# A change to a kernel

A Trainium2 kernel in raw Bass. Each change is traced through the code before it is run; then its result is given, and at the end why.

## The inputs

From the reference program:

~~~python
kernel_name = 'mk_macaron_d2_jaxref_r8_8a0c21'
~~~

The reference program's inputs, by name, type and shape:

~~~text
L0_attn_x: float32 [2, 512, 256]
L0_attn_Wa: float32 [256, 256]
L0_attn_Wx: float32 [256, 256]
L0_attn_ba: float32 [256]
L0_attn_bx: float32 [256]
L0_attn_Lam: float32 [256]
L0_ffn_gate_w: float32 [32, 256]
L0_ffn_bias_corr: float32 [32]
L0_ffn_up_w: float32 [32, 128, 256]
L0_ffn_down_w: float32 [32, 256, 128]
L0_ffn_shared_up_w: float32 [512, 256]
L0_ffn_shared_down_w: float32 [256, 512]
L1_attn_W_qkv: float32 [256, 768]
L1_attn_b_qkv: float32 [768]
L1_attn_W_out: float32 [256, 256]
L1_attn_b_out: float32 [256]
L1_ffn_wq_gate: int32 [704, 256]
L1_ffn_s_gate: float32 [704]
L1_ffn_wq_up: int32 [704, 256]
L1_ffn_s_up: float32 [704]
L1_ffn_wq_down: int32 [256, 704]
L1_ffn_s_down: float32 [256]
~~~

## The kernel

This version passes the check below. Parts that the changes do not touch are left out, as marked.

~~~python
from contextlib import ExitStack
import numpy as np
import concourse.bass as bass
from concourse import mybir
F32 = mybir.dt.float32
F16 = mybir.dt.float16
BF16 = mybir.dt.bfloat16
I32 = mybir.dt.int32
F32R = mybir.dt.float32r
ALU = mybir.AluOpType
ACT = mybir.ActivationFunctionType
AX = mybir.AxisListType
P = 128
D = 256
KD = D // P
T = 1024
NT = T // P
SEQ = 512
NB = T // SEQ
TH = NT // NB
# ... lines 21 to 43 left out
HID = 704
HID_TILES = [128, 128, 112, 112, 112, 112]
HID_AT = [sum(HID_TILES[:i]) for i in range(len(HID_TILES))]
NHID = len(HID_TILES)
ZERO_POINT = 128.0
MOE, RECUR, QFFN, ATTN = "moe", "recur", "qffn", "attn"
STAGES = [MOE, RECUR, MOE, QFFN, ATTN, QFFN]
LAST = len(STAGES)
# ... lines 52 to 62 left out
    def mark(self, name, *which, by=1):
        self.total[name] = self.total.get(name, 0) + by
        self.values[(name, *which)] = self.total[name]
        return self.sem(name), by
    def at(self, name, *which):
        return self.sem(name), self.values.get((name, *which), 1)
def build(nc, a, counts):
    with ExitStack() as ctx:
        counts.start(lambda name: ctx.enter_context(nc.semaphore(name)))
        mark, at = counts.mark, counts.at
        def mark16(name, *which):
            return mark(name, *which, by=16)
        def sb(name, shape, dt=F32):
            return ctx.enter_context(nc.sbuf_tensor(name, shape, dt))
        x = sb("x", [P, NT, D])
        xn = sb("xn", [P, NT, D])
        xnT = sb("xnT", [P, KD, T])
# ... lines 80 to 82 left out
        def pool_sb(name, shape):
            return pools.enter_context(nc.sbuf_tensor(name, shape, F32))
        big = pool_sb("big", [P, 2, 8192])
        xt = pool_sb("xt", [P, 8192])
        rt = pool_sb("rt", [P, 4096])
        rg = pool_sb("rg", [P, 6144])
# ... lines 89 to 94 left out
        sdown_w = gs[:, 64 + KD * HS:64 + KD * HS + MS * D].rearrange("p (m d) -> p m d", m=MS)
        q_in = big[:, 0, :].bitcast(I32)
        wqkv = rt[:, 0:KD * 3 * D].rearrange("p (k h) -> p k h", k=KD)
        wout = rt[:, KD * 3 * D:KD * 4 * D].rearrange("p (k h) -> p k h", k=KD)
        pools.close()
# ... lines 100 to 107 stand in the diff
                 for i, n in enumerate((16384, 8192, 4096, 6144, 4480, 2304))]
        qg_w = qw[:, 0:KD * HID].rearrange("p (k h) -> p k h", k=KD)
        qu_w = qw[:, KD * HID:2 * KD * HID].rearrange("p (k h) -> p k h", k=KD)
        qd_w = qw[:, 2 * KD * HID:2 * KD * HID + NHID * D].rearrange("p (m d) -> p m d", m=NHID)
        ident = sb("ident", [P, P])
# ... lines 113 to 132 left out
        sgu_half = sb("sgu_half", [P, NHID])
# ... lines 134 to 169 left out
        is_b = xt[:, 4096:4608].bitcast(F16).rearrange("p (j b e) -> p j b e", j=NT, b=SLOT_B)
        inv = xt[:, 4608:4736].rearrange("p (u e) -> p u e", e=EQ)
        inv_sum = xt[:, 4736:4768]
        ksel = xt[:, 5120:6144].rearrange("p (j k e) -> p j k e", j=NT, k=TOPK)
        xeT = [xt[:, q * 1024:(q + 1) * 1024].rearrange("p (k e b a) -> p k e b a", k=KD, e=EQ, b=SLOT_B)
               for q in range(NQ)]
        picked = xt[:, :].rearrange("p (j k d) -> p j k d", j=NT, k=TOPK)
        RING_XE = 8
        xe = rg[:, 0:2048].rearrange("p (r d) -> p r d", r=RING_XE)
        relu_e = rg[:, 2048:3072].rearrange("p (r c) -> p r c", r=2)
        hid_e = rg[:, 3072:4096].rearrange("p (r c) -> p r c", r=2)
        ye = rg[:, 4096:6144].rearrange("p (r e d) -> p r e d", r=2, e=4)
        relu_s = sb("relu_s", [P, 2, SEQ])
        hid_s = sh[:, 0:MS * T].rearrange("p (m t) -> p m t", m=MS)
        decay = rg[:, 0:2048].rearrange("p (m t) -> p m t", m=KD)
# ... lines 185 to 192 stand in the diff
        MAX_UNITS = [(3, 0, 2), (3, 2, 2), (2, 0, 2), (2, 2, 2), (1, 0, 4), (0, 0, 4)]
        NMU = len(MAX_UNITS)
        Q, K = 0, 1
# ... lines 196 to 198 left out
        parts = [xt[:, i * 3072:(i + 1) * 3072].bitcast(BF16)
# ... lines 200 to 211 left out
        ctx_n = xn
# ... lines 213 to 215 left out
        smax_dram = nc.dram_tensor("smax_dram", [NG, 3 * HG, SEQ], BF16).ap()
        ps = ctx.enter_context(nc.psum_tensor("ps", [P, 8, 512], F32))
# ... lines 218 to 225 left out
        def max_view(u, qt):
            two = ps[:, 2 * (u % 2):2 * (u % 2) + 2, :]
            if qt == 2:
                return two[:, :, 0:3 * P]
            if qt == 0:
# ... lines 231 to 236 stand in the diff
        PLACE = {(hh, kt): (c, col) for c, piece in enumerate(PIECES) for hh, kt, col in piece}
        DVE_LOWS = 2
        def hid_lo(n, u):
            return "hid_lo_dve" if n == 3 and u < DVE_LOWS else "hid_lo"
        block = ctx.enter_context(nc.Block())
        @block.sync
        def _(sp):
            for j in range(NT):
                sp.dma_start(x[:, j, :], x_v[:, j, :]).then_inc(*mark16(f"x_in{j}"))
            sp.dma_start(bias_corr[:], a["bias_corr"].partition_broadcast(P)).then_inc(*mark16("bias_in"))
            sp.dma_start(gate_w, a["gate"]).then_inc(*mark16("gate_in"))
            sp.dma_start(sup_w, a["sup"]).then_inc(*mark16("sup_in"))
            sp.dma_start(sdown_w, a["sdown"]).then_inc(*mark16("sdown_in"))
            for q in range(4):
                sp.dma_start(up_w[:, :, 8 * q:8 * q + 8, :], a["up"][:, :, 8 * q:8 * q + 8, :])\
                    .then_inc(*mark16(f"up_in{q}"))
                sp.dma_start(down_w[:, 8 * q:8 * q + 8, :], a["down"][:, 8 * q:8 * q + 8, :])\
                    .then_inc(*mark16(f"down_in{q}"))
            for i, name in enumerate(("ba", "bx", "lam")):
                sp.dma_start(rec_in[:, i, :], a[name]).then_inc(*mark16("rec_in"))
            sp.dma_start(wa[:], a["wa"]).then_inc(*mark16("wa_in"))
            sp.dma_start(wx[:], a["wx"]).then_inc(*mark16("wx_in"))
            for w, name in ((v_bias, "bv"), (out_bias, "bout"), (sd_row, "s_down")):
                sp.dma_start(w[:], a[name].partition_broadcast(P)).then_inc(*mark16("rows_in"))
            for i, name in enumerate(("bq", "bk")):
                sp.dma_start(qk_bias[:, i, :], a[name]).then_inc(*mark16("qkb_in"))
            for m, (r0, n) in enumerate(zip(HID_AT, HID_TILES)):
                sp.dma_start(sg_col[0:n, m:m + 1], a["s_gate"][r0:r0 + n, :]).then_inc(*mark16("scol_in"))
                sp.dma_start(su_col[0:n, m:m + 1], a["s_up"][r0:r0 + n, :]).then_inc(*mark16("scol_in"))
            def expert_stores(n):
                f = moe_at[n]
                xn_rows = xn_dram[f].rearrange("(j p) d -> p j d", p=P)
                for h in range(NB):
                    sp.wait_ge(*at("xn", n, TH * h + TH - 1))
                    sp.dma_start(xn_rows[:, TH * h:TH * h + TH, :], xn[:, TH * h:TH * h + TH, :])\
                        .then_inc(*mark16(f"xn_out{h}", n))
                ye_rows = ye_dram[f].rearrange("(e c) d -> c e d", c=CAP)
                for g in range(E // 4):
                    sp.wait_ge(*at("ye", n, g, 1))
                    sp.dma_start(ye_rows[:, 4 * g:4 * g + 4, :], ye[:, g % 2, :, :])\
                        .then_inc(*mark16(f"ye_out{g % 2}", n, g))
# ... lines 278 to 280 left out
            sp.dma_start(q_in[:, 0:KD * HID].rearrange("p (k h) -> p k h", k=KD), a["wq_gate"])\
                .then_inc(*mark16("qg_in"))
            sp.dma_start(q_in[:, KD * HID:2 * KD * HID].rearrange("p (k h) -> p k h", k=KD), a["wq_up"])\
                .then_inc(*mark16("qu_in"))
            for m, (r0, w) in enumerate(zip(HID_AT, HID_TILES)):
                c = 2 * KD * HID + m * D
                sp.dma_start(q_in[0:w, c:c + D], a["wq_down"][r0:r0 + w, :]).then_inc(*mark16("qd_in"))
# ... lines 288 to 294 stand in the diff
                for i in (Q, K):
                    sp.wait_ge(*at("qk_parts", 2 * c + i))
                    dst = part_dram[i, :, heads, :, tok].rearrange("s h r t -> (h r) s t")
                    sp.dma_start(dst, parts[i][:, m, :, tok]).then_inc(*mark16(f"part_out{c}{i}"))
                for i in (Q, K):
                    sp.wait_ge(*at(f"part_out{c}{i}"))
                    if c == 0:
                        sp.wait_ge(*at("x", 4, NT - 1))
                    for s, which in enumerate(SLOTS[i]):
# ... lines 304 to 316 stand in the diff
            sp.wait_ge(*at("out"))
        @block.gpsimd
        def _(pool):
            g = nc.gpsimd
            def triangle(dst, cmp, mult, step, fill):
                g.affine_select(out=dst, in_=dst, compare_op=cmp, fill=fill, base=0,
                                pattern=[[step, P]], channel_multiplier=mult).then_inc(*mark("const"))
            g.memset(ident[:], 0.0).then_inc(*mark("cleared"))
# ... lines 325 to 332 left out
            g.affine_select(out=identb[:], in_=identb[:], compare_op=ALU.not_equal, fill=1.0, base=0,
                            pattern=[[-1, P]], channel_multiplier=1).then_inc(*mark("const", "ident"))
# ... lines 335 to 337 left out
            g.iota(own_int[:], pattern=[[-1, EQ]], base=0, channel_multiplier=1).then_inc(*mark("own_int"))
# ... lines 339 to 346 left out
            def rstd_half(n, h):
                pool.wait_ge(*at("veps", n, h))
                g.tensor_tensor(rstd[:, TH * h:TH * h + TH], veps[:, TH * h:TH * h + TH], minus_half[:],
                                ALU.pow).then_inc(*mark("rstd", n, h))
# ... lines 351 to 357 left out
            def gathers(n):
# ... lines 359 to 361 left out
                for u in range(NQ * SLOT_B):
# ... lines 363 to 368 left out
                    elif n == 2:
                        pool.wait_ge(*at("state", NB * KD - 1))
                    g.indirect_dma_start(xe[:, u % RING_XE, :], None, xn_dram[f][:, :],
                                         bass.IndirectOffsetOnAxis(ap=from_token[:, u:u + 1], axis=0))\
                        .then_inc(*mark16(f"xe{u % RING_XE}", n, u))
# ... lines 374 to 377 left out
                for j in range(NT):
                    for k in range(TOPK):
                        i = j * TOPK + k
                        g.indirect_dma_start(picked[:, j, k, :], None, ye_dram[f][:, :],
                                             bass.IndirectOffsetOnAxis(ap=ye_row[:, i:i + 1], axis=0))\
                            .then_inc(*mark16(f"picked{j}", n))
                    if j == TH:
                        rstd_half(n + 1, 0)
            def q_low(n):
                for u in range(DVE_LOWS if n == 3 else 0, NB * NHID):
                    b, m = divmod(u, NHID)
# ... lines 389 to 395 stand in the diff
            rstd_half(0, 0)
            rstd_half(0, 1)
            square_shared(0, 0, NB * MS - 2)
            gathers(0)
            rstd_half(1, 1)
            rstd_half(2, 0)
            rstd_half(2, 1)
            square_shared(2, 0, NB * MS - 2)
            gathers(2)
            rstd_half(3, 1)
            q_low(3)
            pool.wait_ge(*at("hid_lo", 3, NB * NHID - 1))
            rstd_half(4, 1)
# ... lines 409 to 411 left out
            pool.wait_ge(*at("k_ones"))
            pool.wait_ge(*at("rows_in"))
            for j in range(NT):
                pool.wait_ge(*at("xn", 4, j))
                g.tensor_tensor(x[:, j, :], x[:, j, :], out_bias[:], ALU.add).then_inc(*mark("x_bias", j))
            rstd_half(5, 0)
            rstd_half(5, 1)
            q_low(5)
        @block.scalar
        def _(act):
            s = nc.scalar
            def evac_xnT(n, b):
                for u in (2 * b, 2 * b + 1):
                    act.wait_ge(*at("tr", n, u))
                    src = ps[:, u % 2, :].rearrange("p (k t) -> p k t", k=KD)
                    s.activation(xnT[:, :, u * 256:(u + 1) * 256], src, ACT.Copy).then_inc(*mark("xnT", n, u))
            def evac_ye(n, g):
                for q in range(2):
# ... lines 430 to 433 left out
                    s.activation(ye[:, g % 2, 2 * q:2 * q + 2, :],
                                 ps[:, 5 + u % 3, :].rearrange("p (e d) -> p e d", e=2), ACT.Copy)\
                        .then_inc(*mark("ye", n, g, q))
            def expert_layer(n):
# ... lines 438 to 453 left out
                def evac_xeT(u):
                    act.wait_ge(*at("xe_t", n, u))
                    for k in range(KD):
                        s.activation(xeT_dst(u, k), xeT_src(u, k), ACT.Copy).then_inc(*mark("xeT_act", n, u, k))
# ... lines 458 to 479 left out
            for b in range(NB):
                evac_xnT(1, b)
                tok = slice(b * SEQ, (b + 1) * SEQ)
# ... lines 483 to 486 left out
                for m in range(KD):
                    u = KD * b + m
                    act.wait_ge(*at("proj_r", u))
                    s.activation(decay[:, m, tok], ps[:, 2 + 2 * (u % 2), :], ACT.Tanh, scale=0.5,
                                 bias=lam[:, 8, m:m + 1]).then_inc(*mark("tanh_r", u))
                    act.wait_ge(*at("proj_i", u))
                    s.activation(drive[:, m, tok], ps[:, 3 + 2 * (u % 2), :], ACT.Tanh, scale=0.5,
                                 bias=lam[:, 9, m:m + 1]).then_inc(*mark("tanh_i", u))
                    act.wait_ge(*at("tanh_r", u))
                    s.activation(decay[:, m, tok], decay[:, m, tok], ACT.Exp, scale=lam[:, 10, m:m + 1],
                                 bias=lam[:, 10, m:m + 1]).then_inc(*mark("decay", u))
                    act.wait_ge(*at("decay", u))
                    s.activation(state[:, m, tok], decay[:, m, tok], ACT.Square).then_inc(*mark("decay2", u))
                for m in range(KD):
                    u = KD * b + m
                    act.wait_ge(*at("decay2", u))
# ... lines 503 to 524 stand in the diff
                        if u >= 2:
                            act.wait_ge(*at("gated", n, u - 2))
                        s.activation(tanh_q[0:w, u % 2, :], ps[0:w, 2 + 2 * (u % 2), :], ACT.Tanh,
# ... lines 528 to 533 stand in the diff
            for u in range(NB * 2 * KD):
                if u % (2 * KD) == 0:
                    evac_xnT(4, u // (2 * KD))
                b, m, i = u // 4, u // 2 % 2, u % 2
# ... lines 538 to 544 left out
                s.activation(parts[i][:, m, 0, b * SEQ:(b + 1) * SEQ], qk_f[:, u % 4, :], ACT.Copy)\
                    .then_inc(*mark("qk_p0", u))
            def evac_ctx(gr):
                act.wait_ge(*at("pv", 2 * gr + 1))
# ... lines 549 to 554 stand in the diff
                    act.wait_ge(*at("st", u))
                    if pair >= 2:
                        act.wait_ge(*at("pv", pair - 2))
                    s.activation(prob[:, pair % 2, c, :], ps[:, 4 + u % 2, :], ACT.Exp)\
# ... lines 559 to 570 stand in the diff
            links = [0]
            def link(ins):
                links[0] += 1
                ins.then_inc(*mark("dve_step"))
# ... lines 575 to 578 left out
            def ln_stats(n, h, done=0):
                for j in range(TH * h + done, TH * h + TH):
                    tile_stats(n, j)
                dve.wait_ge(*at("stats", n, TH * h + TH - 1))
                for j in range(TH * h, TH * h + TH):
                    last = v.bn_aggr(mv[:, j, :], stats[:, j, :])
                link(last)
                half = slice(TH * h, TH * h + TH)
                v.tensor_scalar(veps[:, half], mv[:, half, 1], EPS, None, ALU.add).then_inc(*mark("veps", n, h))
            def ln_norm(n, h):
                dve.wait_ge(*at("rstd", n, h))
# ... lines 590 to 596 stand in the diff
            def halves(n, update):
                update(0)
                update(1)
                if n < LAST:
                    ln_stats(n, 0)
                update(2)
                if n < LAST:
                    ln_norm(n, 0)
                update(3)
                if n < LAST:
                    ln_stats(n, 1)
                    ln_norm(n, 1)
            def route(n):
                dve.wait_ge(*at("tanh_s", n))
                link(v.tensor_scalar(scores, scores, 0.5, 0.5, ALU.mult, ALU.add))
                dve.wait_ge(*at("bias_in"))
                link(v.tensor_tensor(corrected, scores, bias_corr[:].unsqueeze(1).to_broadcast([P, NT, E]), ALU.add))
# ... lines 614 to 662 left out
                def onehots(part):
# ... lines 664 to 672 left out
                    v.tensor_tensor(is_b[:, :, :, own], is_b[:, :, :, own],
                                    token_id[:, :, own].unsqueeze(2).to_broadcast(shape), ALU.mult)\
                        .then_inc(*mark("onehot", n, part))
                def inverse(part):
                    dve.wait_ge(*at("inv_mm", n, part))
                    u = slice(SLOT_B * FILLED[part][0], SLOT_B * (FILLED[part][-1] + 1))
                    count = u.stop - u.start
                    v.tensor_tensor(inv[:, u, :], ps[:, 2, u.start * EQ:u.stop * EQ].rearrange("p (u e) -> p u e", e=EQ),
                                    own_expert[:].unsqueeze(1).to_broadcast([P, count, EQ]), ALU.mult)\
                        .then_inc(*mark("inv", n, part))
                    dve.wait_ge(*at("inv", n, part))
                    link(v.tensor_reduce(inv_sum[:, u], inv[:, u, :], AX.X, ALU.add))
                    v.tensor_copy(from_token[:, u], inv_sum[:, u]).then_inc(*mark("from_token", n, part))
# ... lines 686 to 760 left out
            def quantised_weights(i):
                if i == 0:
                    dve.wait_ge(*at("shared_out", 2, NT // 2 - 1))
                if i < 2:
                    dve.wait_ge(*at(("qg_in", "qu_in")[i]))
                    part = slice(i * KD * HID, (i + 1) * KD * HID)
                    v.tensor_scalar(qw[:, part], q_in[:, part], -ZERO_POINT, None, ALU.add)\
                        .then_inc(*mark("q_weights"))
                else:
                    dve.wait_ge(*at("qd_in"))
                    for c0, n_, w in ((0, 2, 128), (2, 4, 112)):
                        part = slice(2 * KD * HID + c0 * D, 2 * KD * HID + (c0 + n_) * D)
# ... lines 773 to 806 left out
            def gate_input(u):
                b, m = divmod(u, KD)
                tok = slice(b * SEQ, (b + 1) * SEQ)
                dve.wait_ge(*at("tanh_i", u))
                v.scalar_tensor_tensor(drive[:, m, tok], drive[:, m, tok], 1.0, xnT[:, m, tok],
                                       ALU.add, ALU.mult).then_inc(*mark("drive0", u))
            def scan(b):
                for m in range(KD):
                    u = KD * b + m
                    tok = slice(b * SEQ, (b + 1) * SEQ)
# ... lines 817 to 820 left out
                    v.tensor_tensor_scan(state[:, m, tok], decay[:, m, tok], drive[:, m, tok], 0.0,
                                         ALU.mult, ALU.add).then_inc(*mark("state", u))
            def recurred(b):
                for q in (2 * b, 2 * b + 1):
                    dve.wait_ge(*at("state_t", q))
                    for j in (2 * q, 2 * q + 1):
                        v.tensor_tensor(x[:, j, :], x[:, j, :], ps[:, 6 + q % 2, (j % 2) * D:(j % 2 + 1) * D],
                                        ALU.add).then_inc(*mark("x", 2, j))
                ln_stats(2, b)
            expert_layer(0)
            gate_input(0)
            ln_norm(1, 1)
# ... lines 833 to 837 left out
            ln_norm(2, 0)
            scan(1)
            recurred(1)
            ln_norm(2, 1)
            def x_low(n, b):
# ... lines 843 to 870 stand in the diff
                if q:
                    dve.wait_ge(*at("x", n + 1, 2 * q - 1))
                link(v.tensor_tensor(scaled, ps[:, 6 + q % 2, :].rearrange("p (j d) -> p j d", j=2),
                                     sd_row[:].unsqueeze(1).to_broadcast([P, 2, D]), ALU.mult))
                for j in (2 * q, 2 * q + 1):
                    v.tensor_tensor(x[:, j, :], x[:, j, :], scaled[:, j % 2, :], ALU.add)\
                        .then_inc(*mark("x", n + 1, j))
            def quantised_second(n):
                x_low(n, 1)
                for u in range(NHID, NB * NHID):
                    hidden(n, u)
                    if u == NHID + 2:
                        quantised_out(n, 0)
                    if u == NHID + 3:
                        quantised_out(n, 1)
                    if u == NHID + 4 and n < LAST:
                        ln_stats(n + 1, 0)
                if n < LAST:
                    ln_norm(n + 1, 0)
                quantised_out(n, 2)
                quantised_out(n, 3)
                if n < LAST:
                    ln_stats(n + 1, 1)
                    ln_norm(n + 1, 1)
            def before_quantised(j):
                if j == TH:
                    x_low(3, 0)
                if j == TH + 1:
                    hidden(3, 0)
                if j == TH + 2:
                    for u in (1, 2):
                        hidden(3, u)
                        hidden_low(3, u - 1)
            expert_layer(2, before_quantised)
            hidden(3, 3)
            ln_norm(3, 1)
            hidden(3, 4)
            hidden(3, 5)
# ... lines 909 to 911 left out
            def split_qk(u):
                b, m, i = u // 4, u // 2 % 2, u % 2
                tok = slice(b * SEQ, (b + 1) * SEQ)
# ... lines 915 to 920 left out
            def values(w):
                dve.wait_ge(*at("proj_v", w))
                v.tensor_tensor(val[:, 2 * w:2 * w + 2, 0:NH * VW].rearrange("p j (h c) -> p j h c", h=NH)[:, :, :, 0:HD],
                                ps[:, 6 + w % 2, :].rearrange("p (j h c) -> p j h c", j=2, h=NH),
                                v_bias[:].rearrange("p (h c) -> p h c", h=NH).unsqueeze(1)
                                .to_broadcast([P, 2, NH, HD]), ALU.add).then_inc(*mark("val", w))
# ... lines 927 to 937 left out
            def split_maxima(gr):
# ... lines 939 to 943 left out
                link(v.scalar_tensor_tensor(smax_r[:], smax[:, r], -1.0, smax_p[:, r, :, 0, :],
                                            ALU.mult, ALU.subtract))
                link(v.tensor_copy(smax_p[:, r, :, 1, :], smax_r[:]))
                v.tensor_tensor(smax_p[:, r, :, 2, :], smax_r[:], smax_p[:, r, :, 1, :], ALU.subtract)\
# ... lines 948 to 953 left out
            def context(gr):
                b, h0 = gr * HG // NH, gr * HG % NH
                dve.wait_ge(*at("ctx_mm", gr))
                src = ps[:, 7, :].rearrange("p (q h c) -> p q h c", q=TH, h=HG)
                link(v.reciprocal(den[:, gr % 2], src[:, :, :, HD]))
# ... lines 959 to 983 stand in the diff
        def _(pe):
            t = nc.tensor
            reader = {}
            def take(bank, *read):
                if bank in reader:
                    pe.wait_ge(*at(*reader[bank]))
                reader[bank] = read
            def transposes(n, b, read="xnT"):
                for u in (2 * b, 2 * b + 1):
                    take(u % 2, read, n, u)
                    for j in (2 * u, 2 * u + 1):
                        pe.wait_ge(*at("xn", n, j))
                        for k in range(KD):
                            last = t.transpose(ps[:, u % 2, k * 256 + (j % 2) * P:k * 256 + (j % 2 + 1) * P],
                                               xn[:, j, k * P:(k + 1) * P], ident[:])
                    last.then_inc(*mark("tr", n, u))
            def logits(n, b):
# ... lines 1001 to 1003 left out
                for j in range(TH * b, TH * b + TH):
                    pe.wait_ge(*at("xnT", n, j // 2))
# ... lines 1006 to 1017 left out
            def expert_layer(n):
# ... lines 1019 to 1032 left out
                for part, parts_ in enumerate(FILLED):
                    pe.wait_ge(*at("onehot", n, part))
# ... lines 1035 to 1040 left out
                    last.then_inc(*mark("inv_mm", n, part))
# ... lines 1042 to 1085 left out
                for u in range(NT // 2):
                    bank = 3 + u % 2
                    take(bank, "shared_out", n, u)
                    pe.wait_ge(*at("hid_s", n, NB * MS - 1))
# ... lines 1090 to 1094 left out
            pe.wait_ge(*at("const", "ident"))
# ... lines 1096 to 1100 left out
            def gates(b):
# ... lines 1102 to 1104 left out
                for m in range(KD):
                    u = KD * b + m
                    pe.wait_ge(*at("xnT", 1, 2 * b + 1))
# ... lines 1108 to 1114 left out
            def states(b):
                for q in (2 * b, 2 * b + 1):
                    pe.wait_ge(*at("state", KD * b + KD - 1))
                    take(6 + q % 2, "x", 2, 2 * q + 1)
                    for j in (2 * q, 2 * q + 1):
                        for m in range(KD):
                            c = (j % 2) * D + m * P
                            last = t.transpose(ps[:, 6 + q % 2, c:c + P], state[:, m, j * P:(j + 1) * P], ident[:])
# ... lines 1123 to 1128 left out
            states(1)
            for u in range(2):
                shared_up(2, u)
            transposes(2, 1)
# ... lines 1133 to 1139 stand in the diff
                    pe.wait_ge(*at("hid_lo", n, (q // 2 + 1) * NHID - 1))
                    for j in (2 * q, 2 * q + 1):
                        for m, w in enumerate(HID_TILES):
                            for part in range(2):
                                last = t.matmul(ps[:, 6 + q % 2, (j % 2) * D:(j % 2 + 1) * D],
                                                hid_r[0:w, part, m, j * P:(j + 1) * P], qd_w[0:w, m, :],
                                                start=(m == 0 and part == 0),
                                                stop=(m == NHID - 1 and part == 1))
                    last.then_inc(*mark("q_down", n, q))
                for u in range(NB * NHID):
                    b, m = divmod(u, NHID)
                    if m == 0:
                        if b:
                            transposes(n, b, "x_lo")
                        pe.wait_ge(*at("x_lo", n, 2 * b + 1))
                    c, w = HID_AT[m], HID_TILES[m]
                    for wt, name, bank, read in ((qg_w, "q_gate", 2 + 2 * (u % 2), "gated"),
                                                 (qu_w, "q_up", 3 + 2 * (u % 2), "hid32")):
                        take(bank, read, n, u)
# ... lines 1159 to 1167 stand in the diff
                if n < LAST:
                    transposes(n + 1, 0)
                down(3)
            quantised(3)
            pe.wait_ge(*at("wqkv_in"))
            for b in range(NB):
                if b:
                    transposes(4, b)
                pe.wait_ge(*at("xnT", 4, 2 * b + 1))
                for u in range(4 * b, 4 * b + 4):
                    m, i = u // 2 % 2, u % 2
                    take(2 + u % 2, "qk_f", u)
                    for k in range(KD):
                        c = i * D + m * P
                        last = t.matmul(ps[:, 2 + u % 2, :], wqkv[:, k, c:c + P], xnT[:, k, b * SEQ:(b + 1) * SEQ],
# ... lines 1183 to 1220 left out
            def scores_exp(pair, c):
                b, h = divmod(pair * 2, NH)
                if c == 0 and pair % 2 == 0:
                    pe.wait_ge(*at(f"smax_in{pair // 2 % 2}", pair // 2))
# ... lines 1225 to 1235 left out
            def weighted_values(pair):
                b, h = divmod(pair * 2, NH)
                pe.wait_ge(*at("prob", pair * 5 + 4))
                pe.wait_ge(*at("val", 2 * b + 1))
                if pair % 2 == 0:
                    take(6, "ctx_u", pair // 2)
                for kt in range(TH):
                    for hh in range(2):
                        piece, col = PLACE[hh, kt]
                        row = 32 * ((h + hh) % HG)
                        first = (h + hh) * VW
                        last = t.matmul(ps[row:row + 32, 6, kt * P:SEQ], val[:, TH * b + kt, first:first + 32],
                                        prob[:, pair % 2, piece, col:col + SEQ - kt * P],
                                        start=(kt == 0), stop=(kt == TH - 1))
                last.then_inc(*mark("pv", pair))
            def transpose_context(gr):
                pe.wait_ge(*at("ctx_u", gr))
                take(7, "ctx", gr)
# ... lines 1254 to 1260 stand in the diff
                        scores_max(gr, i)
                    for _ in range(2 if pieces and i < 4 else 1 if pieces else 0):
                        pair, c = pieces.pop(0)
                        scores_exp(pair, c)
                        if c == 2 and pair:
                            weighted_values(pair - 1)
                    if i == 1 and 0 < gr <= NG:
# ... lines 1268 to 1293 stand in the diff
        return w.reshape(k, P, *w.shape[1:]).swapaxes(0, 1)
    f = {k: np.asarray(v) for k, v in inputs.items()}
    wqkv = f["L1_attn_W_qkv"].reshape(D, NH, 3, HD).transpose(0, 2, 1, 3).reshape(D, 3 * D)
    bqkv = f["L1_attn_b_qkv"].reshape(NH, 3, HD).transpose(1, 0, 2).reshape(3, D)
    out = {
        "x": f["L0_attn_x"],
        "gate": rows(f["L0_ffn_gate_w"].T, KD),
        "bias_corr": f["L0_ffn_bias_corr"],
        "sup": rows(f["L0_ffn_shared_up_w"].T, KD),
        "sdown": rows(f["L0_ffn_shared_down_w"].T, MS),
        "up": rows(f["L0_ffn_up_w"].transpose(2, 0, 1), KD),
        "down": f["L0_ffn_down_w"].transpose(2, 0, 1),
        "wa": rows(f["L0_attn_Wa"].T, KD),
        "wx": rows(f["L0_attn_Wx"].T, KD),
# ... lines 1308 to 1337 left out
~~~

## The check

Each version is built for the chip and then run in the instruction-level simulator with its race detector on. The run must end, and the outputs must be finite and agree with the reference within bounds. A version can fail by a data race, a semaphore race, a deadlock, NaN or inf, wrong values, a read of memory that it has not written, or a refusal by the build. The simulator fills memory that was never written with NaN and refuses most reads of bytes that still belong to an earlier tile. The race detector takes semaphore waits and drains, with what follows from them, as order. Queue order serves between TensorE's matmuls and transposes, except in the row-tile case below; on another engine it does not order a compute instruction's write after an earlier compute instruction's read, whatever the distance. It also counts as data races, when nothing orders them, two engines on one PSUM bank and 32-partition quadrant, reads included; two matmuls from different row tiles of one tiling mode into one bank and quadrant; and two Pool instructions in which different Q7 cores both read or both write the same 16 partitions, the cores being counted from each operand's start partition. A wait on an engine's compute instruction covers its earlier compute instructions. Most reads of SBUF or PSUM bytes last written under another tensor's name are refused, padding included.

## Change 1, to the kernel above

~~~diff
--- before.py
+++ after.py
@@ -100,8 +100,10 @@
         base = ExitStack()
         with base:
             hid_r = base.enter_context(nc.sbuf_tensor("hid_r", [P, 2, NHID, T], F32R))
-            base.enter_context(nc.sbuf_tensor("pad_a", [P, 2 * 8192 - 2 * NHID * T + 8192 + 4096], F32))
-            xr = base.enter_context(nc.sbuf_tensor("xr", [P, 2, KD, T], F32R))
+            base.enter_context(nc.sbuf_tensor("pad_a", [P, 2 * 8192 - 2 * NHID * T], F32))
+            xr_b = base.enter_context(nc.sbuf_tensor("xr_b", [P, 2, KD, T], F32R))
+            base.enter_context(nc.sbuf_tensor("pad_c", [P, 8192 - 2 * KD * T + 4096], F32))
+            xr_a = base.enter_context(nc.sbuf_tensor("xr_a", [P, 2, KD, T], F32R))
             base.enter_context(nc.sbuf_tensor("pad_b", [P, 6144 - 2 * KD * T], F32))
             qw = base.enter_context(nc.sbuf_tensor("qw", [P, 4480], F32R))
         again = [ctx.enter_context(nc.sbuf_tensor(f"pool{i}", [P, n], F32))
@@ -185,8 +187,9 @@
         drive = rg[:, 2048:4096].rearrange("p (m t) -> p m t", m=KD)
         state = rg[:, 4096:6144].rearrange("p (m t) -> p m t", m=KD)
         tanh_q = relu_s
-        gated = rg[:, 4096:5120].rearrange("p (r t) -> p r t", r=2)
-        hid32 = rg[:, 5120:6144].rearrange("p (r t) -> p r t", r=2)
+        xr = {3: xr_a, 5: xr_b}
+        gated = {n: w[:, 4096:5120].rearrange("p (r t) -> p r t", r=2) for n, w in ((3, rg), (5, xt))}
+        hid32 = {n: w[:, 5120:6144].rearrange("p (r t) -> p r t", r=2) for n, w in ((3, rg), (5, xt))}
         scaled = gs[:, 0:512].rearrange("p (j d) -> p j d", j=2)
         HG = 4
         NG = NB * NH // HG
@@ -231,6 +234,7 @@
                 return two[:, 0, :].rearrange("p (h w) -> p h w", w=P)
             return two.rearrange("p b c -> p (b c)").rearrange("p (h w) -> p h w", w=(qt + 1) * P)
         smax_bank = ps[0:3 * HG, 7, 0:SEQ // 2].bitcast(BF16)
+        OUT_BANK = (2, 3, 6, 7)
         LAG = 2
         PIECES = [[(0, 0, 0)], [(0, 1, 0), (0, 3, 384)], [(0, 2, 0), (1, 2, 256)],
                   [(1, 0, 0)], [(1, 1, 0), (1, 3, 384)]]
@@ -288,7 +292,7 @@
             sp.wait_ge(*at("x", 3, NT - 1))
             sp.dma_start(wqkv, a["wqkv"]).then_inc(*mark16("wqkv_in"))
             sp.dma_start(wout, a["wout"]).then_inc(*mark16("wout_in"))
-            for c in range(NB * KD):
+            def stack_rows(c):
                 b, m = divmod(c, KD)
                 tok = slice(b * SEQ, (b + 1) * SEQ)
                 heads = slice(8 * m, 8 * m + 8)
@@ -304,13 +308,19 @@
                         sp.dma_start(stack[i][s * HD:(s + 1) * HD, heads, tok],
                                      part_dram[i, which, heads, :, tok].rearrange("h r t -> r h t"))\
                             .then_inc(*mark16(f"stack_in{c}{i}"))
-            for gr in range(NG):
+            def maxima_rows(gr):
                 b, h0 = gr * HG // NH, gr * HG % NH
                 sp.wait_ge(*at("smax_t", gr))
                 sp.dma_start(smax_dram[gr], smax_t[:, gr % 2, :]).then_inc(*mark16(f"smax_out{gr % 2}", gr))
                 sp.wait_ge(*at(f"smax_out{gr % 2}", gr))
                 sp.dma_start(stack[Q][KS:KS + 3, h0:h0 + HG, b * SEQ:(b + 1) * SEQ],
-                            smax_dram[gr].rearrange("(s h) t -> s h t", s=3)).then_inc(*mark16(f"smax_in{gr % 2}", gr))
+                             smax_dram[gr].rearrange("(s h) t -> s h t", s=3)).then_inc(*mark16(f"smax_in{gr % 2}", gr))
+            stack_rows(0)
+            stack_rows(1)
+            for gr in range(NG):
+                maxima_rows(gr)
+                if gr + 2 < NB * KD:
+                    stack_rows(gr + 2)
             for j in range(NT):
                 sp.wait_ge(*at("x", LAST, j))
                 sp.dma_start(out_v[:, j, :], x[:, j, :]).then_inc(*mark16("out"))
@@ -389,7 +399,7 @@
                     w = HID_TILES[m]
                     tok = slice(b * SEQ, (b + 1) * SEQ)
                     pool.wait_ge(*at("hid_hi", n, u))
-                    g.tensor_tensor(hid_r[0:w, 1, m, tok], hid32[0:w, u % 2, :], hid_r[0:w, 0, m, tok].bitcast(F32),
+                    g.tensor_tensor(hid_r[0:w, 1, m, tok], hid32[n][0:w, u % 2, :], hid_r[0:w, 0, m, tok].bitcast(F32),
                                     ALU.subtract).then_inc(*mark(hid_lo(n, u), n, u))
                     if n < LAST and u == NB * NHID - 2:
                         rstd_half(n + 1, 0)
@@ -503,22 +513,23 @@
                     s.activation(state[:, m, tok], state[:, m, tok], ACT.Sqrt, scale=-1.0, bias=1.0)\
                         .then_inc(*mark("gain", u))
             expert_layer(2)
-            def quantised(n):
-                def x_high(u):
-                    act.wait_ge(*at("tr", n, u))
-                    s.activation(xr[:, 0, :, u * 256:(u + 1) * 256],
-                                 ps[:, u % 2, :].rearrange("p (k t) -> p k t", k=KD), ACT.Copy)\
-                        .then_inc(*mark("x_hi", n, u))
+            def x_high(n, u):
+                act.wait_ge(*at("tr", n, u))
+                s.activation(xr[n][:, 0, :, u * 256:(u + 1) * 256],
+                             ps[:, u % 2, :].rearrange("p (k t) -> p k t", k=KD), ACT.Copy)\
+                    .then_inc(*mark("x_hi", n, u))
+            def quantised(n, evac_ctxT=None):
                 def hid_high(u):
                     b, m = divmod(u, NHID)
                     w = HID_TILES[m]
                     act.wait_ge(*at("hid32", n, u))
-                    s.activation(hid_r[0:w, 0, m, b * SEQ:(b + 1) * SEQ], hid32[0:w, u % 2, :], ACT.Copy)\
+                    s.activation(hid_r[0:w, 0, m, b * SEQ:(b + 1) * SEQ], hid32[n][0:w, u % 2, :], ACT.Copy)\
                         .then_inc(*mark("hid_hi", n, u))
                 act.wait_ge(*at("scol"))
                 for b in range(NB):
-                    x_high(2 * b)
-                    x_high(2 * b + 1)
+                    if n == 3 or b:
+                        x_high(n, 2 * b)
+                        x_high(n, 2 * b + 1)
                     for u in range(b * NHID, (b + 1) * NHID):
                         w = HID_TILES[u % NHID]
                         act.wait_ge(*at("q_gate", n, u))
@@ -528,6 +539,8 @@
                                      scale=sg_half[0:w, u % NHID:u % NHID + 1]).then_inc(*mark("tanh_q", n, u))
                         if u % NHID:
                             hid_high(u - 1)
+                        if n == 5 and u == 1:
+                            evac_ctxT(1)
                     hid_high((b + 1) * NHID - 1)
             quantised(3)
             act.wait_ge(*at("qkb"))
@@ -549,6 +562,11 @@
                 if gr >= 2:
                     act.wait_ge(*at("ctx_mm", gr - 2))
                 s.activation(ctx_u[:, gr % 2, :], ps[:, 6, :], ACT.Copy).then_inc(*mark("ctx_u", gr))
+            def evac_ctxT(b):
+                for u in (2 * b, 2 * b + 1):
+                    act.wait_ge(*at("ctx_tr", u))
+                    src = ps[:, u % 2, :].rearrange("p (k t) -> p k t", k=KD)
+                    s.activation(xnT[:, :, u * 256:(u + 1) * 256], src, ACT.Copy).then_inc(*mark("ctxT", u))
             for pair in range(NB * NH // 2):
                 for c in range(5):
                     u = pair * 5 + c
@@ -559,12 +577,13 @@
                         .then_inc(*mark("prob", u))
                     if c == 3 and pair % 2 == 0 and pair:
                         evac_ctx(pair // 2 - 1)
+                    if c == 4 and pair == 2 * (NG - LAG) :
+                        evac_ctxT(0)
+                    if c == 4 and pair == 2 * (NG - LAG) + 3:
+                        x_high(5, 0)
+                        x_high(5, 1)
             evac_ctx(NG - 1)
-            for u in range(NT // 2):
-                act.wait_ge(*at("ctx_tr", u))
-                src = ps[:, u % 2, :].rearrange("p (k t) -> p k t", k=KD)
-                s.activation(xnT[:, :, u * 256:(u + 1) * 256], src, ACT.Copy).then_inc(*mark("ctxT", u))
-            quantised(5)
+            quantised(5, evac_ctxT)
         @block.vector
         def _(dve):
             v = nc.vector
@@ -590,7 +609,7 @@
                 if n - 1 in moe_at:
                     dve.wait_ge(*at(f"xn_out{h}", n - 1))
                 if n == 5:
-                    dve.wait_ge(*at("ctx_tr", NT // 2 - 1))
+                    dve.wait_ge(*at("ctx_tr", 2 * h + 1))
                 for j in range(TH * h, TH * h + TH):
                     v.tensor_scalar(xn[:, j, :], x[:, j, :], mv[:, j, 0:1], rstd[:, j:j + 1],
                                     ALU.subtract, ALU.mult).then_inc(*mark("xn", n, j))
@@ -843,28 +862,28 @@
                 for u in (2 * b, 2 * b + 1):
                     dve.wait_ge(*at("x_hi", n, u))
                     tok = slice(u * 256, (u + 1) * 256)
-                    v.tensor_tensor(xr[:, 1, :, tok], ps[:, u % 2, :].rearrange("p (k t) -> p k t", k=KD),
-                                    xr[:, 0, :, tok].bitcast(F32), ALU.subtract).then_inc(*mark("x_lo", n, u))
+                    v.tensor_tensor(xr[n][:, 1, :, tok], ps[:, u % 2, :].rearrange("p (k t) -> p k t", k=KD),
+                                    xr[n][:, 0, :, tok].bitcast(F32), ALU.subtract).then_inc(*mark("x_lo", n, u))
             def hidden(n, u):
                 b, m = divmod(u, NHID)
                 w = HID_TILES[m]
                 dve.wait_ge(*at("tanh_q", n, u))
-                v.scalar_tensor_tensor(gated[0:w, u % 2, :], tanh_q[0:w, u % 2, :], 1.0,
+                v.scalar_tensor_tensor(gated[n][0:w, u % 2, :], tanh_q[0:w, u % 2, :], 1.0,
                                        ps[0:w, 2 + 2 * (u % 2), :], ALU.add, ALU.mult)\
                     .then_inc(*mark("gated", n, u))
                 dve.wait_ge(*at("q_up", n, u))
                 dve.wait_ge(*at("gated", n, u))
                 if u >= 2:
                     dve.wait_ge(*at(hid_lo(n, u - 2), n, u - 2))
-                v.scalar_tensor_tensor(hid32[0:w, u % 2, :], ps[0:w, 3 + 2 * (u % 2), :],
-                                       sgu_half[0:w, m:m + 1], gated[0:w, u % 2, :],
+                v.scalar_tensor_tensor(hid32[n][0:w, u % 2, :], ps[0:w, 3 + 2 * (u % 2), :],
+                                       sgu_half[0:w, m:m + 1], gated[n][0:w, u % 2, :],
                                        ALU.mult, ALU.mult).then_inc(*mark("hid32", n, u))
             def hidden_low(n, u):
                 b, m = divmod(u, NHID)
                 w = HID_TILES[m]
                 tok = slice(b * SEQ, (b + 1) * SEQ)
                 dve.wait_ge(*at("hid_hi", n, u))
-                v.tensor_tensor(hid_r[0:w, 1, m, tok], hid32[0:w, u % 2, :], hid_r[0:w, 0, m, tok].bitcast(F32),
+                v.tensor_tensor(hid_r[0:w, 1, m, tok], hid32[n][0:w, u % 2, :], hid_r[0:w, 0, m, tok].bitcast(F32),
                                 ALU.subtract).then_inc(*mark(hid_lo(n, u), n, u))
             def quantised_out(n, q):
                 dve.wait_ge(*at("q_down", n, q))
@@ -959,25 +978,37 @@
                 dst = ctx_n[:, TH * b:TH * b + TH, HD * h0:HD * (h0 + HG)].rearrange("p q (h c) -> p q h c", h=HG)
                 v.tensor_tensor(dst, src[:, :, :, 0:HD], den[:, gr % 2].unsqueeze(3).to_broadcast([P, TH, HG, HD]),
                                 ALU.mult).then_inc(*mark("ctx", gr))
+            def attended(b):
+                for q in (2 * b, 2 * b + 1):
+                    dve.wait_ge(*at("attn_out", q))
+                    dve.wait_ge(*at("x_bias", NT - 1))
+                    for j in (2 * q, 2 * q + 1):
+                        v.tensor_tensor(x[:, j, :], x[:, j, :], ps[:, OUT_BANK[q], (j % 2) * D:(j % 2 + 1) * D],
+                                        ALU.add).then_inc(*mark("x", 5, j))
+                ln_stats(5, b)
             for gr in range(NG + LAG + 1):
                 for i in range(NMU):
                     if gr < NG:
                         maxima(gr, i)
                     if i == 1 and 0 < gr <= NG:
                         store_maxima(gr - 1)
-                    if i == 3 and gr > LAG:
+                    if i == 3 and LAG < gr < NG + LAG:
                         context(gr - LAG - 1)
                 if gr < NG:
                     split_maxima(gr)
-            def attended(q):
-                dve.wait_ge(*at("attn_out", q))
-                dve.wait_ge(*at("x_bias", NT - 1))
-                for j in (2 * q, 2 * q + 1):
-                    v.tensor_tensor(x[:, j, :], x[:, j, :], ps[:, 2 + q % 2, (j % 2) * D:(j % 2 + 1) * D], ALU.add)\
-                        .then_inc(*mark("x", 5, j))
-            halves(5, attended)
+                if gr == NG:
+                    attended(0)
+                if gr == NG + 1:
+                    ln_norm(5, 0)
             x_low(5, 0)
-            for u in range(NHID):
+            context(NG - 1)
+            hidden(5, 0)
+            hidden(5, 1)
+            hidden(5, 2)
+            attended(1)
+            hidden(5, 3)
+            ln_norm(5, 1)
+            for u in range(4, NHID):
                 hidden(5, u)
             quantised_second(5)
         @block.tensor
@@ -1133,7 +1164,8 @@
             logits(2, 1)
             expert_layer(2)
             def quantised(n):
-                transposes(n, 0, "x_lo")
+                if n == 3:
+                    transposes(n, 0, "x_lo")
                 pe.wait_ge(*at("q_weights"))
                 def down(q):
                     take(6 + q % 2, "x", n + 1, 2 * q + 1)
@@ -1159,9 +1191,11 @@
                         for k in range(KD):
                             for part in range(2):
                                 last = t.matmul(ps[0:w, bank, :], wt[:, k, c:c + w],
-                                                xr[:, part, k, b * SEQ:(b + 1) * SEQ],
+                                                xr[n][:, part, k, b * SEQ:(b + 1) * SEQ],
                                                 start=(k == 0 and part == 0), stop=(k == KD - 1 and part == 1))
                         last.then_inc(*mark(name, n, u))
+                    if n == 5 and u < 3:
+                        (lambda: transpose_context(NG - 1), lambda: transpose_attended(1), lambda: project_out(1))[u]()
                     if u in (NHID + 1, NHID + 2):
                         down(u - NHID - 1)
                 down(2)
@@ -1254,7 +1288,27 @@
                 for qt in range(TH):
                     last = t.transpose(ps[:, 7, qt * P:(qt + 1) * P], ctx_u[:, gr % 2, qt * P:(qt + 1) * P], ident[:])
                 last.then_inc(*mark("ctx_mm", gr))
-            for gr in range(NG + LAG + 1):
+            def transpose_attended(b):
+                for u in (2 * b, 2 * b + 1):
+                    take(u % 2, "ctxT", u)
+                    pe.wait_ge(*at("ctx", (b + 1) * (NG // NB) - 1))
+                    for j in (2 * u, 2 * u + 1):
+                        for k in range(KD):
+                            last = t.transpose(ps[:, u % 2, k * 256 + (j % 2) * P:k * 256 + (j % 2 + 1) * P],
+                                               ctx_n[:, j, k * P:(k + 1) * P], ident[:])
+                    last.then_inc(*mark("ctx_tr", u))
+            def project_out(b):
+                pe.wait_ge(*at("wout_in"))
+                for q in (2 * b, 2 * b + 1):
+                    take(OUT_BANK[q], "x", 5, 2 * q + 1)
+                    pe.wait_ge(*at("ctxT", q))
+                    for j in (2 * q, 2 * q + 1):
+                        for k in range(KD):
+                            last = t.matmul(ps[:, OUT_BANK[q], (j % 2) * D:(j % 2 + 1) * D],
+                                            xnT[:, k, j * P:(j + 1) * P], wout[:, k, :],
+                                            start=(k == 0), stop=(k == KD - 1))
+                    last.then_inc(*mark("attn_out", q))
+            for gr in range(NG + LAG):
                 pieces = [(2 * (gr - LAG) + n // 5, n % 5) for n in range(10)] if LAG <= gr < NG + LAG else []
                 for i in range(NMU):
                     if gr < NG:
@@ -1268,26 +1322,12 @@
                         transpose_maxima(gr - 1)
                     if i == 3 and LAG < gr < NG + LAG:
                         transpose_context(gr - LAG - 1)
-                if gr == NG + LAG:
-                    weighted_values(2 * NG - 1)
-                    transpose_context(NG - 1)
-            pe.wait_ge(*at("wout_in"))
-            for u in range(NT // 2):
-                take(u % 2, "ctxT", u)
-                pe.wait_ge(*at("ctx", (u // 2 + 1) * (NG // NB) - 1))
-                for j in (2 * u, 2 * u + 1):
-                    for k in range(KD):
-                        last = t.transpose(ps[:, u % 2, k * 256 + (j % 2) * P:k * 256 + (j % 2 + 1) * P],
-                                           ctx_n[:, j, k * P:(k + 1) * P], ident[:])
-                last.then_inc(*mark("ctx_tr", u))
-            for q in range(NT // 2):
-                take(2 + q % 2, "x", 5, 2 * q + 1)
-                pe.wait_ge(*at("ctxT", q))
-                for j in (2 * q, 2 * q + 1):
-                    for k in range(KD):
-                        last = t.matmul(ps[:, 2 + q % 2, (j % 2) * D:(j % 2 + 1) * D], xnT[:, k, j * P:(j + 1) * P],
-                                        wout[:, k, :], start=(k == 0), stop=(k == KD - 1))
-                last.then_inc(*mark("attn_out", q))
+                if gr == NG:
+                    transpose_attended(0)
+                    project_out(0)
+                if gr == NG + 1:
+                    transposes(5, 0, "x_lo")
+            weighted_values(2 * NG - 1)
             quantised(5)
 def _layouts(inputs):
     def rows(w, k):
~~~

### Trace

1. The diff, in order.
 - Layout: `pad_a` is shortened, `xr_b` and `pad_c` are added, and `xr` becomes `xr_a`.
 - Views: `xr`, `gated` and `hid32` become dicts keyed by layer (3 in `rg`, 5 in `xt`).
 - `OUT_BANK = (2, 3, 6, 7)` is added.
 - Sync: the c loop and gr loop become `stack_rows` and `maxima_rows`, interleaved.
 - Pool: `q_low` uses `hid32[n]`.
 - Scalar: `x_high(n, u)` is hoisted and `evac_ctxT(b)` is called inside the exp loop and in `quantised(5)`. It reads banks 0 and 1 and writes `xnT`.
 - Vector: `attended(b)`, `ln_norm(5, 0)`, `x_low`, `context(NG - 1)` and `hidden` are re-ordered. The xn wait becomes `ctx_tr` 2h+1.
 - Tensor: `transpose_attended`, `project_out` and `transposes(5, 0, "x_lo")` move into the gr loop or into `quantised(5)`.

2. Layout, in words per partition. `hid_r` is 2*6*1024 = 12288 and `pad_a` is 16384-12288 = 4096, so `xr_b` starts at 16384, where `xt` starts, and ends at 20480. `pad_c` is 8192-4096+4096 = 8192, so `xr_a` starts at 28672, the start of `rg`, as the old `xr` did. `pad_b` is 2048 and then `qw` follows at 34816, unchanged. `gated[5]` at `xt[4096:5120]` and `hid32[5]` at `xt[5120:6144]` do not touch `xr_b`. The names are consistent: `xr_b` is written by `x_high` (part 0) and `x_low` (part 1) before any matmul reads it.

3. Is `xt[0:6144]` still in use as `parts` when `x_high(5, 0)` writes it? `parts` covers 2*3072 = 6144 words and is read by the `part_out` DMAs. Sync waits `part_out{c}{i}` before the stack DMAs, and the scores of the last pairs need the last stack rows. The exact tensor-engine wait on `stack_in` is in left-out lines, as are other possible residents of `xt`; nothing printed contradicts the order.

4. Sync interleave. `stack_rows(0)` and `stack_rows(1)` precede the maxima, then gr 0 and 1 each append `stack_rows(2)` and `stack_rows(3)`. NB*KD is 4, so all four are issued. Batch 1 starts at gr 4, after both. Closed on printed order.

5. Constants for the tail. `heads = slice(8 * m, 8 * m + 8)` with KD = 2 gives NH = 16. NG = 2*16//4 = 8 and LAG = 2. Scalar runs pairs 0 to 15, five pieces each, u = pair*5 + c. Tensor runs gr 0 to 9, and gr ≥ 2 holds pairs 2(gr-2) and 2(gr-2)+1.

6. Early trips: gr = 2 holds pairs 0 and 1, and gr = 5 holds pairs 6 and 7; none of the new calls fires there. At gr = 8 the pieces are pairs 12 and 13, u = 60 to 69. The ten pieces are popped 2, 2, 2, 2, 1, 1 over i = 0 to 5, so all ten are issued within the i loop. Only after that loop does `if gr == NG:` run `transpose_attended(0)`, which increments `ctx_tr` for u = 0 and 1.

7. Scalar in the same stretch: `if c == 4 and pair == 2 * (NG - LAG) :` is pair 12, c = 4, u = 64. There `evac_ctxT(0)` starts with `act.wait_ge(*at("ctx_tr", u))` for u = 0. So Scalar finishes Exp 64 and then stops until `ctx_tr` 0, before Exp 65 to 69 of pair 13.

8. Can Tensor reach `transpose_attended(0)` while Scalar stands there? Exp reads `ps[:, 4 + u % 2, :]`, so scores alternate over banks 4 and 5. Pair 13 issues u = 65 (bank 5, last read by Exp 63), u = 66 (bank 4, last read by Exp 64), and u = 67 (bank 5, last read by Exp 65). The first two can go. Piece 67 overwrites the scores that Exp 65 has still to read, and Exp 65 is behind Scalar's wait in its FIFO queue. The wait in `scores_exp` is among the left-out lines. However, the passing kernel reuses these two banks on every piece, and without a wait on `prob` u-2 it would race with Exp. The kernel's idiom for this is `take`, which waits on the bank's last reader.

9. Other ways through: `weighted_values(12)`, called at pair 13 c = 2, waits `prob` 64, which is met. `transpose_context(5)` waits `ctx_u` 5, made by `evac_ctx(5)` at pair 12 c = 3, which is met. So neither of these blocks. Piece 67 does, through bank 5. The cycle is: Scalar waits `ctx_tr` 0, which Tensor issues after piece 69; Tensor waits for Exp 65 before piece 67; Exp 65 is queued behind Scalar's wait. No third engine increments either semaphore.

10. Comparison with the sibling call: `x_high(5, 0)` stands at pair 12+3 = 15, c = 4, the last piece of gr = 9, and `transposes(5, 0, "x_lo")` follows gr = 9. At that point no later scores are owed. The `evac_ctxT(0)` call instead stands one whole pair before the end of its group.

11. Remaining places. `transpose_attended(0)` waits `ctx` 3, done by Vector at gr = 6. Vector's `attended(0)` at gr = 8 waits `attn_out` 0 and 1, which depends on `ctxT`, so Vector would stall too. Vector's `context(7)` needs `ctx_mm` 7, issued in `quantised(5)` after u = 0; `hidden(5, 0)` follows it, and u = 0 and u = 1 use banks 2 to 5, so Tensor is not held. `project_out(1)` in banks 6 and 7 comes after `context(7)` has read bank 7. `evac_ctxT(1)` after `tanh_q` u = 1 needs `ctx_tr` 2 and 3, issued after Tensor's u = 1, so it is reachable.

12. Weighing. The layout, names and tail order hold as far as the printed lines show. The position of `evac_ctxT(0)` closes a cycle between Scalar and Tensor on every schedule, given the two-bank reuse of scores. The forecast is a deadlock around pair 13.

Verdict before the run: it deadlocks (chance of passing: 4 in 100).

### Result

The version deadlocked.

~~~text
DeadlockException: Deadlock detected!
simulate(): machine quiescent with 29 timeline(s) still parked — deadlock:
  core 0 I-1497: parked on SemWait { wait: SyncWait { sync_type: semaphore, id: 226, ant_name: Some("ctx_tr"), wait_mode: sem_ge_imm, wait_value: Some(1), wait_reg: None }, receive_overhead_ns: 8 }
  core 0 I-253: parked on SemWait { wait: SyncWait { sync_type: semaphore, id: 136, ant_name: Some("x"), wait_mode: sem_ge_imm, wait_value: Some(41), wait_reg: None }, receive_overhead_ns: 0 }
  core 0 I-2837: parked on SemWait { wait: SyncWait { sync_type: semaphore, id: 225, ant_name: Some("ctx_mm"), wait_mode: sem_ge_imm, wait_value: Some(6), wait_reg: None }, receive_overhead_ns: 7 }
  core 0 I-5249: parked on SemWait { wait: SyncWait { sync_type: semaphore, id: 222, ant_name: Some("prob"), wait_mode: sem_ge_imm, wait_value: Some(66), wait_reg: None }, receive_overhead_ns: 29 }
[cut]
~~~

## Trying a fix

Steps 7 to 9: `ctx_tr` 1 is Scalar's wait, `prob` 66 is Exp 65, needed before piece 67; `ctx_mm` 6 and `x` 41 follow. `evac_ctxT(0)` belongs after pair 13. Likewise, `hidden(5, 2)` needs `hid_lo` 0, queued behind Pool's `rstd_half(5, 1)`, which needs `attended(1)`.

~~~diff
--- before.py
+++ after.py
@@ -578,5 +578,5 @@
                     if c == 3 and pair % 2 == 0 and pair:
                         evac_ctx(pair // 2 - 1)
-                    if c == 4 and pair == 2 * (NG - LAG) :
+                    if c == 4 and pair == 2 * (NG - LAG) + 1:
                         evac_ctxT(0)
                     if c == 4 and pair == 2 * (NG - LAG) + 3:
@@ -1005,6 +1005,6 @@
             hidden(5, 0)
             hidden(5, 1)
+            attended(1)
             hidden(5, 2)
-            attended(1)
             hidden(5, 3)
             ln_norm(5, 1)
~~~

After Exp 69 Tensor owes nothing to Scalar before `ctx_tr` 0, so the first cycle opens. `attended(1)` needs Tensor's u = 2, which needs only `gated` 0 and `hid32` 0; its `veps` then frees Pool for `hid_lo` 0 before `hidden(5, 2)` waits. Tile sizes and buffers stay the same. The main risk is a race or overlap in `xt` or the early banks, whose left-out residents the deadlock may have hidden. Chance of passing: 80 in 100.

The patched version passed the check.

The pass confirms the two edits together and neither alone; that `hidden(5, 2)` closed a cycle rests on code order. The patch cures both waits by reordering. `evac_ctxT(0)` gives up its place before Exp 65 to 69, and `hidden(5, 2)` now waits for `attended(1)`. Moving `rstd_half(5, 1)` into `q_low(5)` after u = 1 would likely serve too. The line of piece 67's bank wait is left out, but the message's `prob` 66 on Tensor is the count that Exp 65 gives. The patched version was not run on a chip.

"needs only `gated` 0 and `hid32` 0" is false: `transpose_attended(1)` before it waits for `ctx` 7, and `project_out(1)` behind it, which `attended(1)` also needs, waits for `ctxT` 2 and 3.

## Why change 1 failed

An engine works through its queue in order, so a wait placed there must not need anything that depends on work behind it. Before the change, `ctx_tr` was awaited on Scalar only after the whole loop of Exps and `evac_ctx(NG - 1)`, when Tensor had no scores left to issue.

The second cycle breaks the same rule on Vector and Pool. `rstd_half(5, 1)` waits for `veps` of half 1, made by `attended(1)`; that stood after `hidden(5, 2)`, which waits for `hid_lo` 0 from the later `q_low(5)`. Before the change `halves(5, attended)` made both halves of `veps` ahead of every `hidden(5, u)`.

A chip would hang too: the Trainium skill's PSUM page calls ScalarE's, VectorE's and GpSimdE's queues strict FIFO.

The trace in hindsight. The trace's forecast was right, by the right cause; steps 7 and 8 decided it.

Step 12 is false in "tail order hold as far as the printed lines show": `rstd_half(5, 1)` before `q_low(5)` closes a second cycle with `hidden(5, 2)`, which the patched version does not have. Step 11 listed the tail without testing Pool.

Step 11 also places Vector's stall at "`attended(0)` at gr = 8"; Vector parks earlier in that trip, at `context(5)`, i = 3, because piece 67 comes ahead of `transpose_context(5)`.

Step 3's order for the last stack rows rested on left-out lines. The failing run did not test it; the patched version ran to the end with no race reported there.

To carry over. When a wait is moved into an in-order engine's loop, check that the awaited instruction needs nothing queued behind that wait, at the exact trip where it fires. Do it for every engine whose neighbours moved: here Pool's `rstd_half(5, 1)` ahead of `q_low(5)` as well as Scalar's `evac_ctxT(0)`.
